# Reordering of the last pipeline turns across the PE, ACT, DVE and Pool queues, with earlier bias loads, in the attention + GRU kernel

A Trainium2 kernel in raw Bass, reviewed for correctness before it was run.

## The reference

~~~python
import numpy as np
import jax
import jax.numpy as jnp
def _softmax(x, axis=-1):
    return jax.nn.softmax(x, axis=axis)
def _gelu(x):
    return jax.nn.gelu(x, approximate=True)
def _silu(x):
    return jax.nn.silu(x)
def _sigmoid(x):
    return jax.nn.sigmoid(x)
def _layernorm(x, axis=-1, eps=1e-05):
    m = jnp.mean(x, axis=axis, keepdims=True)
    v = jnp.var(x, axis=axis, keepdims=True)
    return (x - m) / jnp.sqrt(v + eps)
def _scatter_add(tgt, idx, src, axis=0):
    return tgt.at[idx].add(src)
def _segment_sum(src, seg, n):
    return jax.ops.segment_sum(src, seg, n)
kernel_name = 'mk_cond_resid_d2_seqx_r8_08b205'
def setup_inputs(seed: int=0):
    np.random.seed(seed)
    _w = jnp.asarray
    def _rec_inputs():
        import jax
        import jax.numpy as jnp
        _rk = jax.random.key(seed)
        x = -0.0003929 + 0.9999 * jax.random.normal(jax.random.fold_in(_rk, 1), (128, 32, 256), jnp.float32)
        _lenS = 32 - jax.random.randint(jax.random.fold_in(_rk, 7), (128,), 0, max(1, 32 // 4) + 1, jnp.int32)
        _lenS2 = 32 - jax.random.randint(jax.random.fold_in(_rk, 8), (128,), 0, max(1, 32 // 4) + 1, jnp.int32)
        cond_2048 = 0.00782532 + 1.00527 * jax.random.normal(jax.random.fold_in(_rk, 11), (128, 256), jnp.float32)
        return (x, cond_2048)
    x, cond_2048 = _rec_inputs()
    def _L0_cond_setup():
        import jax, jax.numpy as jnp
        import numpy as np
        HEADS = 16
        EPS = 1e-06
        def _rms_norm(x, g):
            xf = x.astype(jnp.float32)
            y = xf * jax.lax.rsqrt(jnp.mean(xf * xf, axis=-1, keepdims=True) + EPS)
            return y.astype(x.dtype) * g
        key = jax.random.key(seed)
        ks = jax.random.split(key, 6)
        b, n, dim, emb_dim = (4, 256, 256, 256)
        d_head = dim // HEADS
        return {'x': jax.random.normal(ks[0], (b, n, dim), jnp.float32), 'emb': jax.random.normal(ks[1], (b, 1, emb_dim), jnp.float32), 'W_emb': jax.random.normal(ks[2], (emb_dim, 2 * dim), jnp.float32) * emb_dim ** (-0.5), 'b_emb': jnp.zeros((2 * dim,), jnp.float32), 'g_norm': jnp.ones((dim,), jnp.float32), 'W_qkv': jax.random.normal(ks[3], (dim, 3 * dim), jnp.float32) * dim ** (-0.5), 'g_q': jnp.ones((d_head,), jnp.float32), 'g_k': jnp.ones((d_head,), jnp.float32), 'W_out': jax.random.normal(ks[4], (dim, dim), jnp.float32) * dim ** (-0.5)}
    _L0_cond_all = _L0_cond_setup()
    _L0_cond_in = {k: v for k, v in _L0_cond_all.items() if k in ('W_emb', 'b_emb', 'g_norm', 'W_qkv', 'g_q', 'g_k', 'W_out')}
    del _L0_cond_all
    def _L1_cond_setup():
        import jax, jax.numpy as jnp
        import numpy as np
        B, T, D = (16, 128, 256)
        key = jax.random.key(seed)
        k0, k1, k2, k3 = jax.random.split(key, 4)
        scale = 1.0 / np.sqrt(D)
        return {'initial_state': jax.random.normal(k0, (B, D), jnp.float32), 'inputs': jax.random.normal(k1, (B, T, D), jnp.float32), 'W_ih': jax.random.normal(k2, (D, 3 * D), jnp.float32) * scale, 'W_hh': jax.random.normal(k3, (D, 3 * D), jnp.float32) * scale, 'b_ih': jnp.zeros((3 * D,), jnp.float32), 'b_hh': jnp.zeros((3 * D,), jnp.float32)}
    _L1_cond_all = _L1_cond_setup()
    _L1_cond_in = {k: v for k, v in _L1_cond_all.items() if k in ('W_ih', 'W_hh', 'b_ih', 'b_hh')}
    del _L1_cond_all
    return {'x': x, 'cond_2048': cond_2048, 'L0_cond_W_emb': _L0_cond_in['W_emb'], 'L0_cond_b_emb': _L0_cond_in['b_emb'], 'L0_cond_g_norm': _L0_cond_in['g_norm'], 'L0_cond_W_qkv': _L0_cond_in['W_qkv'], 'L0_cond_g_q': _L0_cond_in['g_q'], 'L0_cond_g_k': _L0_cond_in['g_k'], 'L0_cond_W_out': _L0_cond_in['W_out'], 'L1_cond_W_ih': _L1_cond_in['W_ih'], 'L1_cond_W_hh': _L1_cond_in['W_hh'], 'L1_cond_b_ih': _L1_cond_in['b_ih'], 'L1_cond_b_hh': _L1_cond_in['b_hh']}
def reference(x, cond_2048, L0_cond_W_emb, L0_cond_b_emb, L0_cond_g_norm, L0_cond_W_qkv, L0_cond_g_q, L0_cond_g_k, L0_cond_W_out, L1_cond_W_ih, L1_cond_W_hh, L1_cond_b_ih, L1_cond_b_hh):
    import jax
    import jax.numpy as jnp
    def _L0_cond_ref(x, emb, W_emb, b_emb, g_norm, W_qkv, g_q, g_k, W_out):
        import jax, jax.numpy as jnp
        import numpy as np
        HEADS = 16
        EPS = 1e-06
        def _rms_norm(x, g):
            xf = x.astype(jnp.float32)
            y = xf * jax.lax.rsqrt(jnp.mean(xf * xf, axis=-1, keepdims=True) + EPS)
            return y.astype(x.dtype) * g
        b, n, dim = x.shape
        h = HEADS
        d = dim // h
        scale_shift = emb @ W_emb + b_emb
        scale, shift = jnp.split(scale_shift, 2, axis=-1)
        xn = _rms_norm(x, g_norm) * (1.0 + scale) + shift
        qkv = xn @ W_qkv
        qkv = qkv.reshape(b, n, 3, h, d)
        q, k, v = jnp.moveaxis(qkv, 2, 0)
        q = jnp.swapaxes(q, 1, 2)
        k = jnp.swapaxes(k, 1, 2)
        v = jnp.swapaxes(v, 1, 2)
        q = _rms_norm(q, g_q)
        k = _rms_norm(k, g_k)
        logits = jnp.einsum('bhqd,bhkd->bhqk', q, k) * d ** (-0.5)
        attn = jax.nn.softmax(logits, axis=-1)
        o = jnp.einsum('bhqk,bhkd->bhqd', attn, v)
        o = jnp.swapaxes(o, 1, 2).reshape(b, n, dim)
        return o + o @ W_out
    def _L1_cond_ref(initial_state, inputs, W_ih, W_hh, b_ih, b_hh):
        import jax, jax.numpy as jnp
        import numpy as np
        B, T, D = (16, 128, 256)
        def cell(h, x):
            gi = x @ W_ih + b_ih
            gh = h @ W_hh + b_hh
            i_r, i_z, i_n = jnp.split(gi, 3, axis=-1)
            h_r, h_z, h_n = jnp.split(gh, 3, axis=-1)
            r = jax.nn.sigmoid(i_r + h_r)
            z = jax.nn.sigmoid(i_z + h_z)
            n = jnp.tanh(i_n + r * h_n)
            h_new = (1.0 - z) * n + z * h
            return (h_new, h_new)
        xs = jnp.swapaxes(inputs, 0, 1)
        _, hs = jax.lax.scan(cell, initial_state, xs)
        return jnp.swapaxes(hs, 0, 1)
    x = x + _L0_cond_ref(x, cond_2048[:, None, :], L0_cond_W_emb, L0_cond_b_emb, L0_cond_g_norm, L0_cond_W_qkv, L0_cond_g_q, L0_cond_g_k, L0_cond_W_out)
    x = x + _L1_cond_ref(cond_2048, x, L1_cond_W_ih, L1_cond_W_hh, L1_cond_b_ih, L1_cond_b_hh)
    return x
_drawn_inputs = setup_inputs
def setup_inputs(seed=0):
    import zlib
    import numpy as np
    out = dict(_drawn_inputs(seed))
    spreads = {'L0_cond_b_emb': (0.0, 0.1),
     'L0_cond_g_norm': (1.0, 0.2),
     'L0_cond_g_q': (1.0, 0.2),
     'L0_cond_g_k': (1.0, 0.2),
     'L1_cond_b_ih': (0.0, 0.318),
     'L1_cond_b_hh': (0.0, 0.46)}
    factors = {}
    for name, (base, spread) in spreads.items():
        noise = np.random.default_rng([zlib.crc32(name.encode()), seed]).standard_normal(out[name].shape)
        drawn = base * np.exp(spread * noise) if base else spread * noise
        out[name] = jnp.asarray(drawn.astype(out[name].dtype))
    for name, factor in factors.items():
        out[name] = (out[name] * factor).astype(out[name].dtype)
    return out
~~~

## The kernel before

This version passed the check below.

Parts that the change does not touch are left out, as marked.

~~~python
from contextlib import ExitStack
import concourse.bass as bass
from concourse import mybir
F32 = mybir.dt.float32
F32R = mybir.dt.float32r
ALU = mybir.AluOpType
ACT = mybir.ActivationFunctionType
AX_X = mybir.AxisListType.X
P = 128
B, T, D = 128, 32, 256
HEADS, DH = 16, 16
KC = D // P
GB = P // T
NG = B // GB
HC = HEADS // KC
PB = 32
NB = P // PB
KEY_STRIPS = ((0, 1), (1, 2), (3, 1))
BANK = 512
VW = DH + 1
RMS_EPS = 1e-6
SUM_SCALE_X = (4.0 / D) ** 0.5
SUM_SCALE_QK = (4.0 / DH) ** 0.5
LAG_QK = 3
PE_X2T, PE_V, PE_S, PE_PV, PE_QKT, PE_OUT, PE_XT, PE_QK = 11, 4, 7, 8, 5, 10, 2, 3
ACT_LN, ACT_V, ACT_X2T, ACT_QKT, ACT_EXP, ACT_SQX, ACT_SQK, ACT_OT, ACT_XN, ACT_XHAT = 1, 4, 11, 5, 7, 0, 3, 9, 2, 1
DVE_QKN, DVE_SS, DVE_OT, DVE_MAX, DVE_RCP, DVE_XMOD, DVE_RES, DVE_O, DVE_PT = 4, 3, 8, 6, 7, 1, 9, 7, 6
POOL_XN, POOL_KEYS, POOL_OT, POOL_XLO, POOL_NEWTON = 3, 6, 10, 3, 1
SP_V, SP_KEYS = 5, 6
UNROLL = 4
FIRST_INPUTS = 13
FIRST_NORMED = 4
FIRST_PAIR = 2
FIRST_LOOPED = 16
GATE_LOADS = 11
SHARED_VALUES = (3, 4)
FIRST_SPREAD = 7
def adaptive_attention_gru(
    nc: bass.Bass, x, cond, w_emb, b_emb, g_norm, w_qkv, g_q, g_k, w_out, w_ih, w_hh, b_ih, b_hh, out,
):
    ctx = ExitStack()
    with ctx:
        def sb(name, shape, dt=F32):
            return ctx.enter_context(nc.sbuf_tensor(name, shape, dt))
        def bank(name):
            return ctx.enter_context(nc.psum_tensor(name, [P, BANK], F32))
        def sem(name):
            return ctx.enter_context(nc.semaphore(name))
        ident = sb("ident", [P, P])
        stage_w = sb("stage_w", [P, KC, 3 * D])
        stage_wo = sb("stage_wo", [P, KC, D])
        w_emb_sb = sb("w_emb_sb", [P, KC, 2 * D])
        w_hh_sb = sb("w_hh_sb", [P, KC, 3 * D])
        wqkv_hi = sb("wqkv_hi", [P, KC, 3 * D], F32R)
        wqkv_lo = sb("wqkv_lo", [P, KC, 3 * D], F32R)
        wo_parts = sb("wo_parts", [P, 2, KC, D], F32R)
        wo_hi, wo_lo = wo_parts[:, 0, :, :], wo_parts[:, 1, :, :]
        pair_hi = wo_parts
        wih_hi = sb("wih_hi", [P, KC, 3 * D], F32R)
# ... lines 60 to 89 left out
        NS = 2 * HEADS + 1
# ... lines 91 to 101 left out
        KD, KM = 2 * 2 * 2 * D, 2 * 2 * D
# ... lines 103 to 130 left out
        p_s = ctx.enter_context(nc.psum_tensor("bank3", [P, 2 * BANK], F32))
        p_o = bank("bank5")
        p_qk2 = ctx.enter_context(nc.psum_tensor("bank6", [P, 2 * BANK], F32))
# ... lines 134 to 197 left out
        qkn_ready = sem("qkn_ready")
        v_ready = sem("v_ready")
        v_diag_ready = [sem(f"v_diag_ready{i}") for i in range(4)]
        qkT_ps = sem("qkT_ps")
# ... lines 202 to 246 left out
        def group(base, u, lag, count=NG):
            g = base + (u - lag)
            if isinstance(g, int) and not 0 <= g < count:
                return None
            return g
        def later(g, n):
            return not isinstance(g, int) or g >= n
        def spread(g, slot, parts):
            return (g - slot) * (8 * parts) + 16 * parts
# ... lines 256 to 265 left out
        def turn_is(base, u, number):
            return isinstance(base, int) and base + u == number
        def capped(g, n):
            return min(g + n, NG) if isinstance(g, int) else g + n
        def norm_item(base, u, lag):
            n = group(base, u, lag, NG + LAG_QK)
            return None if isinstance(n, int) and n < LAG_QK else n
        def norm_columns(n):
            return 0, (NS - 1 if isinstance(n, int) and not FIRST_NORMED <= n < NG else NS)
        rz_banks = [p.rearrange("p (c f) -> p c f", c=KC)[:, :, 0:2 * P] for p in (p_qk2[:, :], p_s[:, :])]
        n_banks = [p_qkT, p_o]
        hT_banks = [p_xTw[:, 0:P], p_vx2[:, 0:P]]
        def pair_index(base, n):
            return (base // 4) * 2 + n if isinstance(base, int) else turn[0] * 2 + n
        def has_pair(base, n):
            return not isinstance(base, int) or base // 2 + n < T // 2
        def x2T_pair(u):
            return x2T[:, :].rearrange("p (c u n) -> p c u n", c=KC, n=2 * B)[:, :, u, :]
# ... lines 284 to 297 left out
        def _(sp):
# ... lines 299 to 321 left out
            def place_values(v, slot):
                sp.wait_ge(v_ready, v + 1)
                for b in range(2 if isinstance(v, int) and v in SHARED_VALUES else GB):
                    rows = slice(T * b, T * b + T)
                    sp.dma_start(v_diag[rows, slot, b, :, :].rearrange("p h f -> p (h f)"),
                                 v_rows[rows, slot, :, :].rearrange("p h f -> p (h f)"))\
                      .then_inc(v_diag_ready[slot], 16)
            def place_keys(g, slot):
                sp.wait_ge(k_masked_ready, g + 1)
                strips = KEY_STRIPS[:-1] if isinstance(g, int) and g == NG - 1 else KEY_STRIPS
                for i, (first, count) in enumerate(strips):
                    rows = slice(PB * first, PB * (first + count))
# ... lines 334 to 336 left out
            def body(base, u):
# ... lines 338 to 345 left out
                v = group(base, u, SP_V)
                if v is not None and not (isinstance(v, int) and (v <= 2 or v >= NG - 3)):
                    place_values(v, (u - SP_V) % 4)
                v = group(base, u, SP_V + 1)
                if isinstance(v, int) and v >= NG - 3:
                    place_values(v, (u - SP_V - 1) % 4)
                if turn_is(base, u, SP_KEYS + 1):
# ... lines 353 to 361 left out
            def rows(q, s):
                store_rows(q * 4 + s, s)
                if later(q, 1) or s >= 2:
                    sp.wait_ge(out_done[(s + 2) % 4], 16 * q + (16 if s >= 2 else 0))
                    load_rows(q * 4 + s + 2, (s + 2) % 4)
            for t in range(4):
# ... lines 368 to 378 left out
            for s, done in enumerate(out_done):
                sp.wait_ge(done, 16 * (T // 4) + (16 if s == 3 else 0))
        @block.gpsimd
        def _(pool):
# ... lines 383 to 387 left out
            def mask_keys(k, slot):
                pool.wait_ge(qkT_ready, k + 1)
                if later(k, 2):
                    pool.wait_ge(k_diag_ready[slot], spread(k - 2, slot, len(KEY_STRIPS)))
                if isinstance(k, int) and k == 0:
                    pool.wait_ge(vec_ready, 3)
                pool.tensor_tensor(k_masked[:, slot, :, :],
# ... lines 395 to 397 left out
            def shift(g, slot):
                pool.wait_ge(xmod_ready, g + 1)
                if isinstance(g, int) and g == 0:
                    pool.wait_ge(mod_ready, 1)
                if later(g, 2):
# ... lines 403 to 435 left out
            def newton(n, nslot):
# ... lines 437 to 439 left out
                pool.tensor_tensor(a, y0, y0, ALU.mult).then_inc(newton_step, 1)
                pool.wait_ge(newton_step, (n - LAG_QK) * 3 + 1)
                pool.tensor_tensor(b, a, ss[:, nslot, lo:hi], ALU.mult).then_inc(newton_step, 1)
                pool.wait_ge(newton_step, (n - LAG_QK) * 3 + 2)
                pool.tensor_tensor(a, threes[:, lo:hi], b, ALU.subtract).then_inc(newton_step, 1)
                pool.wait_ge(newton_step, (n - LAG_QK) * 3 + 3)
                pool.tensor_tensor(rs[:, nslot, lo:hi], a, y0, ALU.mult).then_inc(rs_ready, 1)
            def body(base, u):
                g = group(base, u, POOL_XN)
                if g is not None:
                    shift(g, (u - POOL_XN) % 2)
                k = group(base, u, POOL_KEYS)
                if k is not None:
                    mask_keys(k, (u - POOL_KEYS) % 2)
                if turn_is(base, u, POOL_XLO + 1):
                    first_state()
                o = group(base, u, POOL_OT)
                if o is not None and not turn_is(base, u, NG - 1 + POOL_OT):
                    attention_low_part(o, (u - POOL_OT) % 2)
                g = group(base, u, POOL_XLO)
                if g is not None:
                    input_low_part(g, (u - POOL_XLO) % 2)
                n = norm_item(base, u, POOL_NEWTON)
                if n is not None:
                    newton(n, (u - POOL_NEWTON) % 2)
                if turn_is(base, u, NG + 5):
                    summed_biases()
                for i in range(2 * KC):
                    if turn_is(base, u, NG + (1, 3, 6, 6)[i]):
                        gate_weights(i // 2, i % 2)
                    if turn_is(base, u, NG + (5, 6, 7, 7)[i]):
                        state_weights(i // 2, i % 2)
            def state_weights(k, half):
                cols = slice(half * 3 * P, half * 3 * P + 3 * P)
                pool.wait_ge(whh_hi_ready, k + 1)
                pool.tensor_tensor(wqkv_lo[:, k, cols], w_hh_sb[:, k, cols], wqkv_hi[:, k, cols].bitcast(F32),
                                   ALU.subtract).then_inc(whh_lo_ready, 1)
            pool.memset(threes[:, :], 3.0).then_inc(threes_ready, 1)
            pool.memset(square_qk[:, :, DH:DH + 1], 4.0 * RMS_EPS).then_inc(eps_ready, 1)
            pool.memset(v_rows[:, :, :, DH:VW], 1.0).then_inc(ones_ready, 1)
            pool.memset(v_diag[:, :, :, :, :], 0.0).then_inc(ones_ready, 1)
            pool.wait_ge(threes_ready, 1)
            pool.wait_ge(ones_ready, 2)
            pool.wait_ge(qk_loaded[1], 16)
            pool.tensor_copy(wqkv_hi[:, 1, 0:2 * D], stage_w[:, 1, 0:2 * D]).then_inc(wqk_hi_ready[1], 1)
            pool.wait_ge(wqk_hi_ready[1], 1)
            pool.wait_ge(first_norm, 6)
            pool.tensor_tensor(wqkv_lo[:, 1, 0:2 * D], stage_w[:, 1, 0:2 * D], wqkv_hi[:, 1, 0:2 * D].bitcast(F32),
                               ALU.subtract).then_inc(wqk_ready, 1)
            pipeline(pool, body, NG - 1 + POOL_OT)
            pool.wait_ge(x2T_ready, NG)
            def high_pair(u, slot):
# ... lines 492 to 500 left out
            def step(base, s):
                t = base + s
                for c in range(KC):
                    pool.wait_ge(z_ready[c], t + 1)
                    pool.tensor_tensor(zh[:, c, :], z_g[:, c, :], h[:, (s + 3) % 4, c * P:c * P + P],
                                       ALU.mult).then_inc(zh_ready[c], 1)
                if isinstance(t, int) and t == T - 1:
                    return
                pool.wait_ge(h_ready[0], t + 1)
# ... lines 510 to 512 left out
                pair = (s + 3) // 2
                if later(t, 1) and has_pair(base, pair):
                    if s % 2 == 0:
                        low_pair(pair_index(base, pair), pair % 2)
                    else:
                        high_pair(pair_index(base, pair), pair % 2)
            gru_steps(pool, step)
        @block.scalar
        def _(act):
# ... lines 522 to 557 left out
            def second_norms():
                second = slice(FIRST_PAIR, FIRST_NORMED)
                act.wait_ge(ssx_ready, FIRST_NORMED)
                act.activation(norm_first[:, 2, second], norm_first[:, 0, second], ACT.Ln).then_inc(ln_ready, LAG_QK)
                act.wait_ge(ln_ready, LAG_QK)
                act.activation(norm_first[:, 3, second], norm_first[:, 2, second], ACT.Exp, scale=-0.5)\
                   .then_inc(rs0_ready, LAG_QK)
            def value_weights():
                act.wait_ge(wv_loaded, 16)
# ... lines 567 to 573 left out
            def place_values(v, first, last):
                act.wait_ge(v_ready, v + 1)
                for b in range(first, last):
                    rows = slice(T * b, T * b + T)
# ... lines 578 to 607 left out
            def roots(n, nslot):
                lo, hi = norm_columns(n)
                act.wait_ge(ssqk_ready, n - LAG_QK + 1)
                if hi == NS:
                    act.wait_ge(ssx_ready, n + 1)
# ... lines 613 to 616 left out
            def values(v, slot):
                act.wait_ge(v_ps, v + 1)
                if later(v, 4):
                    act.wait_ge(o_ps, v - 3)
                act.copy(v_rows[:, slot, :, 0:DH], p_v.rearrange("p (h d) -> p h d", h=HEADS)).then_inc(v_ready, 1)
            def result(d):
                act.wait_ge(x2T_ps, d + 1)
                act.copy(x2T[:, :].rearrange("p (c t g b) -> p c t g b", c=KC, t=T, b=GB)[:, :, :, d, :],
# ... lines 625 to 634 left out
            out_groups = out.rearrange("(g b) t d -> (b t) g d", b=GB)
            def store_results(o, slot):
                act.wait_ge(x2_ready, o + 1)
                groups = out_groups[:, bass.ds(o - 1, 2), :] if not isinstance(o, int) else out_groups[:, o - 1:o + 1, :]
                act.dma_start(groups, x2[:, slot - 1:slot + 1, :]).then_inc(x2_stored[slot // 2], 16)
            def queries_keys(g, slot):
                act.wait_ge(qkT_ps, g + 1)
                if later(g, 2):
# ... lines 643 to 648 left out
            def input_squares(n, nslot):
                if isinstance(n, int):
                    if n % 4 == 0:
                        act.wait_ge(x_loaded[n // 4], 16)
# ... lines 653 to 655 left out
                act.wait_ge(ssx_ready, n)
                if later(n, LAG_QK + 2):
                    act.wait_ge(rs_ready, n - LAG_QK - 1)
                act.sem_inc(square_x_free, 1)
                act.activation(square_x[:, :], x_in[:, n, :], ACT.Square, scale=SUM_SCALE_X,
                               accum_out=ss[:, nslot, NS - 1:NS]).then_inc(ssx_ready, 1)
            def query_key_squares(g, slot):
                act.wait_ge(qk_ps, g + 1)
                if isinstance(g, int) and g == 0:
                    act.wait_ge(eps_ready, 2)
                act.activation(square_qk[:, :, 0:DH], p_qk[slot][:, :].rearrange("p (h d) -> p h d", d=DH), ACT.Square,
# ... lines 667 to 673 left out
            def input_high_part(m, slot):
                act.wait_ge(xn_ready, m + 1)
                if later(m, 2):
                    act.wait_ge(v_ps, m - 1)
                act.copy(xn_hi[:, slot, :], xn[:, slot, :]).then_inc(xn_hi_ready, 1)
            def scaled_input(n, slot):
                first = isinstance(n, int) and n < FIRST_NORMED
                if first and n < FIRST_PAIR:
                    act.wait_ge(first_norm, 6)
                elif first:
                    act.wait_ge(second_norm, 4)
                else:
                    act.wait_ge(rs_ready, n - LAG_QK + 1)
                if later(n, 2):
                    act.wait_ge(xT_ps, n - 1)
                act.sem_inc(xhat_free, 1)
                act.activation(xhat[:, slot, :], x_in[:, n, 0:D], ACT.Copy,
                               scale=norm_first[:, 6, n:n + 1] if first else rs[:, slot, NS - 1:NS])\
                   .then_inc(xhat_ready, 1)
            def body(base, u):
                n = norm_item(base, u, ACT_LN)
                if n is not None:
                    roots(n, (u - ACT_LN) % 2)
                v = group(base, u, ACT_V)
                if v is not None:
                    values(v, (u - ACT_V) % 4)
                if turn_is(base, u, NG - 1 + ACT_X2T):
                    act.wait_ge(gates_clear[1], 1)
                    set_gates(1)
                    first_pair_columns()
                    last_pair_columns()
                d = group(base, u, ACT_X2T)
                if d is not None:
                    result(d)
                    if (u - ACT_X2T) % 2 == 1:
                        store_results(d, (u - ACT_X2T) % 4)
                g = group(base, u, ACT_QKT)
                if g is not None:
                    queries_keys(g, (u - ACT_QKT) % 2)
                g = group(base, u, ACT_EXP)
                if g is not None:
                    exponentials(g, (u - ACT_EXP) % 2)
                for c in range(KC):
                    if turn_is(base, u, NG + c):
                        gate_weights(c)
                n = group(base, u, ACT_SQX)
                if n is not None and later(n, FIRST_NORMED):
                    input_squares(n, (u - ACT_SQX) % 2)
                g = group(base, u, ACT_SQK)
                if g is not None:
                    query_key_squares(g, (u - ACT_SQK) % 2)
                g = group(base, u, ACT_OT)
                if g is not None:
                    attention_high_part(g, (u - ACT_OT) % 2)
                if turn_is(base, u, NG - 2 + ACT_OT):
                    act.preload_act_table(ACT.Sigmoid)
                m = group(base, u, ACT_XN)
                if m is not None:
                    input_high_part(m, (u - ACT_XN) % 2)
                n = group(base, u, ACT_XHAT)
                if n is not None and not turn_is(base, u, ACT_XHAT + 1):
                    scaled_input(n, (u - ACT_XHAT) % 2)
                if turn_is(base, u, ACT_XHAT):
                    shifts()
                    scaled_input(1, 1)
                    second_squares()
                for i in range(2 * KC):
                    if turn_is(base, u, GATE_LOADS + i):
                        load_gate_weights(i)
                if turn_is(base, u, ACT_XN):
                    second_norms()
                    value_weights()
                    first_state()
                for v in SHARED_VALUES:
                    if turn_is(base, u, v + ACT_V):
                        place_values(v, 2, GB)
                for i in range(4):
                    if turn_is(base, u, NG + i // 2):
                        load_bias(i)
                if turn_is(base, u, NG - 1 + ACT_QKT):
                    last_keys()
                for k in range(KC):
                    if turn_is(base, u, NG + ACT_V + k):
                        state_weights(k)
                if turn_is(base, u, NG - 3 + ACT_OT):
                    act.wait_ge(bias_ready, 1)
                    act.wait_ge(gates_clear[0], 1)
                    set_gates(0)
            pipeline(act, body, NG - 1 + ACT_X2T)
            def step(base, s):
                t = base + s
                e = s % 2
                if later(t, 1):
                    for c in range(KC):
                        act.wait_ge(hT_ps[c], t)
                        act.copy(hT_hi[:, c, :], hT_banks[c]).then_inc(hi_ready[c], 1)
                    if not (isinstance(t, int) and t == T - 1):
                        set_gates(1 - e)
                def reset_gate(c):
                    act.wait_ge(rz_ps[c], t + 1)
                    act.activation(r_g[:, c, :], rz_banks[e][:, c, 0:P], ACT.Sigmoid).then_inc(r_ready[c], 1)
# ... lines 775 to 789 left out
        def _(dve):
# ... lines 791 to 824 left out
            def second_norms():
                second = [norm_first[:, i, FIRST_PAIR:FIRST_NORMED] for i in range(7)]
                dve.wait_ge(rs0_ready, LAG_QK)
                dve.tensor_tensor(second[4], second[3], second[3], ALU.mult).then_inc(second_norm, 1)
                dve.wait_ge(second_norm, 1)
# ... lines 830 to 843 left out
            def output_weights():
# ... lines 845 to 853 left out
                dve.tensor_tensor(wo_lo[:, :, :], stage_wo[:, :, :], wo_hi[:, :, :].bitcast(F32),
                                  ALU.subtract).then_inc(wo_ready, 1)
            def normalized(g, slot, nslot):
                dve.wait_ge(rs_ready, g + 1)
                if later(g, 2):
# ... lines 859 to 892 left out
            def reciprocals(o, slot):
                dve.wait_ge(o_ps, o + 1)
                dve.reciprocal(inv_sum[:, slot, :], o_heads[:, :, DH]).then_inc(inv_ready, 1)
            def attention_output(o, slot):
                dve.wait_ge(inv_ready, o + 1)
                dve.tensor_tensor(o_sb[:, slot, :].rearrange("p (n d) -> p n d", d=DH), o_heads[:, :, 0:DH],
                                  inv_sum[:, slot, :].unsqueeze(2).broadcast_to([P, HEADS, DH]),
                                  ALU.mult).then_inc(o_ready, 1)
            def modulated(g, slot):
                dve.wait_ge(xT_ps, g + 1)
                if isinstance(g, int) and g == 0:
                    dve.wait_ge(scale_ready, 1)
                if later(g, 2):
                    dve.wait_ge(xn_ready, g - 1)
                dve.tensor_tensor(xmod[:, slot, :].rearrange("p (c b t) -> p c b t", c=KC, b=GB),
                                  p_xT.rearrange("p (c b t) -> p c b t", c=KC, b=GB),
                                  mod_scale[:, :, g, :].unsqueeze(3).broadcast_to([P, KC, GB, T]),
                                  ALU.mult).then_inc(xmod_ready, 1)
            def residual(o, slot):
                dve.wait_ge(w_ps, o + 1)
                if later(o, 4):
                    dve.wait_ge(x2T_ps, o - 3)
                    dve.wait_ge(x2_stored[slot // 2], (o - slot) * 4)
                dve.tensor_tensor(x2[:, slot, :], p_w, x_in[:, o, 0:D], ALU.add).then_inc(x2_ready, 1)
            def probs_transposed(g, slot):
                dve.wait_ge(probs_ready, g + 1)
                if later(g, 2):
                    dve.wait_ge(o_ps, g - 1)
                dve.transpose(probsT[:, slot, :, :].rearrange("p h q -> p (h q)"), logits[:, slot, :])\
                   .then_inc(probsT_ready, 1)
            def body(base, u):
                g = group(base, u, DVE_QKN)
                if g is not None:
                    normalized(g, (u - DVE_QKN) % 2, (u - DVE_QKN + LAG_QK) % 2)
                g = group(base, u, DVE_SS)
                if g is not None:
                    sums_of_squares(g, u % 2)
                o = group(base, u, DVE_OT)
                if o is not None:
                    attention_transposed(o, (u - DVE_OT) % 2)
                g = group(base, u, DVE_MAX)
                if g is not None:
                    maxima(g, (u - DVE_MAX) % 2)
                    shifted_scores(g, (u - DVE_MAX) % 2)
                o = group(base, u, DVE_RCP)
                if o is not None:
                    reciprocals(o, (u - DVE_RCP) % 2)
                g = group(base, u, DVE_XMOD)
                if g is not None:
                    modulated(g, (u - DVE_XMOD) % 2)
                last_attention = turn_is(base, u, NG - 1 + DVE_O)
                if last_attention:
                    attention_output(NG - 1, (u - DVE_O) % 2)
                o = group(base, u, DVE_RES)
                if o is not None:
                    residual(o, (u - DVE_RES) % 4)
                if turn_is(base, u, NG - 1 + DVE_OT):
                    last_low_part((u - DVE_OT) % 2)
                o = group(base, u, DVE_O)
                if o is not None and not last_attention:
                    attention_output(o, (u - DVE_O) % 2)
                g = group(base, u, DVE_PT)
                if g is not None:
                    probs_transposed(g, (u - DVE_PT) % 2)
                if turn_is(base, u, 0):
                    modulation()
                if turn_is(base, u, DVE_XMOD):
                    weights_and_gains()
                if turn_is(base, u, DVE_XMOD + 1):
                    second_norms()
                    value_weights()
                if turn_is(base, u, 5):
                    output_weights()
            pipeline(dve, body, NG - 1 + DVE_RES)
            def first_pair_low(columns, done):
                dve.tensor_tensor(pair_columns(pair_lo[:, 0, :, :])[:, :, :, columns],
                                  pair_columns(x2T_pair(0))[:, :, :, columns],
                                  pair_columns(pair_hi[:, 0, :, :].bitcast(F32))[:, :, :, columns],
                                  ALU.subtract).then_inc(done, 1)
            dve.wait_ge(first_pair_hi, 1)
            first_pair_low(slice(0, B - GB), first_pair_lo)
            dve.wait_ge(x2T_ready, NG)
            dve.wait_ge(pair_hi_ready, 1)
            first_pair_low(slice(B - GB, B), pair_lo_ready)
            def step(base, s):
                t = base + s
                e = s % 2
                hn, xn_gate = n_banks[e][:, 0:D], n_banks[e][:, D:2 * D]
                last = isinstance(t, int) and t == T - 1
                def cols(c):
                    return slice(c * P, c * P + P)
# ... lines 984 to 996 left out
                def new_state(c):
                    dve.wait_ge(zn_ready[c], t + 1)
                    dve.wait_ge(zh_ready[c], t + 1)
                    if c == 0 and later(t, 4):
                        dve.wait_ge(y_ready, t - 3)
                    dve.tensor_tensor(h[:, s, cols(c)], zh[:, c, :], zn[:, c, :], ALU.subtract)\
# ... lines 1003 to 1030 left out
        def _(pe):
            def products(dst, hi, lo, whi, wlo, start=True):
                terms = [(a[c], w[c]) for c in range(KC) for a, w in ((hi, whi), (hi, wlo), (lo, whi))]
                for i, (a, w) in enumerate(terms):
                    last = pe.matmul(dst, a, w, start=start and i == 0, stop=i == len(terms) - 1,
                                     skip_group_check=True)
                return last
# ... lines 1038 to 1071 left out
            def state_block(e, block):
                return n_banks[e][:, 0:D] if block == "n" else rz_banks[e][:, block, :]
            def input_block(e, block):
                return n_banks[e][:, D:2 * D] if block == "n" else rz_banks[e][:, block, :]
            def state_high(e, block, k):
                add_product(state_block(e, block), hT_hi[:, k, :], wqkv_hi, k, block)
# ... lines 1078 to 1102 left out
            def query_key_products(g, slot):
                if isinstance(g, int) and g == 0:
                    first_query_key_products()
                    return
# ... lines 1107 to 1117 left out
                        pe.wait_ge(wv_ready, 1)
                    for c in range(KC):
                        last = pe.matmul(p_v, x_part[:, 0, c * P:c * P + P], w_part[:, c, 2 * D:3 * D],
                                         start=i + c == 0, stop=i + c == len(terms), skip_group_check=True)
                last.then_inc(v_ps, 1)
            def value_projection(g, slot):
                if isinstance(g, int) and g == 0:
                    first_value_projection()
                    return
                if later(g, 1):
                    pe.wait_ge(v_ready, g)
                hi, lo = projection_input(slot)
                products(p_v, hi, lo, [wqkv_hi[:, c, 2 * D:3 * D] for c in range(KC)],
                         [wqkv_lo[:, c, 2 * D:3 * D] for c in range(KC)]).then_inc(v_ps, 1)
            def input_transposes(g, slot):
                pe.wait_ge(xhat_ready, g + 1)
                if later(g, 1):
                    pe.wait_ge(xmod_ready, g)
                for c in range(KC):
                    last = pe.transpose(p_xT[:, c * P:c * P + P], xhat[:, slot, c * P:c * P + P], ident[:, :])
                last.then_inc(xT_ps, 1)
            def result_transposes(d, slot):
                pe.wait_ge(x2_ready, d + 1)
                pe.wait_ge(v_ready, capped(d, PE_X2T - PE_V))
                if later(d, 1):
                    pe.wait_ge(x2T_ready, d)
                for c in range(KC):
                    last = pe.transpose(p_x2T[:, c * P:c * P + P], x2[:, slot, c * P:c * P + P], ident[:, :])
                last.then_inc(x2T_ps, 1)
            def query_key_transposes(g, slot):
                pe.wait_ge(qkn_ready, g + 1)
                if later(g, 1):
                    pe.wait_ge(qkT_ready, g)
                for m in range(2 * KC):
                    last = pe.transpose(p_qkT[:, m * P:m * P + P], qkn[:, slot, m * P:m * P + P], ident[:, :])
                last.then_inc(qkT_ps, 1)
            def scores(g, slot):
                pe.wait_ge(k_diag_ready[slot], spread(g, slot, len(KEY_STRIPS)))
                if later(g, 1):
                    pe.wait_ge(logits_ready, g)
                pe.sem_inc(scores_clear, 1)
                for c in range(KC):
                    for b in range(GB):
                        for i in range(2):
                            rows = slice(2 * PB * i, 2 * PB * i + 2 * PB)
                            last = pe.matmul(s_tiles[i][T * b:T * b + T, c * P:c * P + P]
                                             .rearrange("p (r n k) -> p n r k", r=2, k=T),
# ... lines 1165 to 1177 left out
                        dst = p_o[32 * j:32 * j + 32, 0:GB * HEADS // 4 * VW]\
                            .rearrange("p (b n f) -> p b n f", b=GB, f=VW)[:, :, hq, :]
                        last = pe.matmul(dst, probsT[:, slot, column, :], v_diag[:, place, :, head, :],
                                         start=True, stop=True)
                last.then_inc(o_ps, 1)
            def output_projection(g, slot):
                if isinstance(g, int) and g == NG - 1:
                    pe.wait_ge(last_low, 1)
                else:
                    pe.wait_ge(oT_lo_ready, g + 1)
                pe.wait_ge(xmod_ready, capped(g, PE_OUT - PE_XT))
                if isinstance(g, int) and g == 0:
                    pe.wait_ge(wo_ready, 1)
                if later(g, 1):
                    pe.wait_ge(x2_ready, g)
                products(p_w, [oT_hi[:, slot, c * P:c * P + P] for c in range(KC)],
                         [oT_lo[:, slot, c * P:c * P + P] for c in range(KC)],
                         [wo_hi[:, c, :] for c in range(KC)], [wo_lo[:, c, :] for c in range(KC)])\
                    .then_inc(w_ps, 1)
            def body(base, u):
                if turn_is(base, u, PE_QK):
                    keep_busy(p_qk[1], 5)
                d = group(base, u, PE_X2T)
                if d is not None:
                    result_transposes(d, (u - PE_X2T) % 4)
                g = group(base, u, PE_V)
                if g is not None:
                    value_projection(g, (u - PE_V) % 2)
                if turn_is(base, u, NG - 1 + PE_QKT):
                    query_key_transposes(NG - 1, (u - PE_QKT) % 2)
                g = group(base, u, PE_S)
                if g is not None:
                    scores(g, (u - PE_S) % 2)
                if turn_is(base, u, NG - 2 + PE_QKT):
                    query_key_transposes(NG - 2, (u - PE_QKT) % 2)
                g = group(base, u, PE_PV)
                if g is not None:
                    attention_products(g, (u - PE_PV) % 2, (u - PE_PV) % 4)
                g = group(base, u, PE_QKT)
                if g is not None and not (isinstance(g, int) and g >= NG - 2):
                    query_key_transposes(g, (u - PE_QKT) % 2)
                if turn_is(base, u, NG - 1 + PE_OUT):
                    pe.wait_ge(logits_ready, NG)
                    pe.wait_ge(o_ready, NG)
                    clear_gates(1).then_inc(gates_clear[1], 1)
                g = group(base, u, PE_OUT)
                if g is not None:
                    output_projection(g, (u - PE_OUT) % 2)
                g = group(base, u, PE_XT)
                if g is not None:
                    input_transposes(g, (u - PE_XT) % 2)
                if turn_is(base, u, PE_QK):
                    keep_busy(p_qk[1], 9)
                g = group(base, u, PE_QK)
                if g is not None:
                    query_key_products(g, (u - PE_QK) % 2)
                if turn_is(base, u, NG - 1 + PE_QKT):
                    pe.wait_ge(qkn_ready, NG - 1)
                    unread_products([rz_banks[0][:, 0, :]], 6)
                if turn_is(base, u, NG + PE_QKT):
                    pe.wait_ge(qkn_ready, NG)
                    pe.wait_ge(qkT_ready, NG)
                    unread_products([rz_banks[0][:, 0, :], rz_banks[0][:, 1, :]], 3)
                    clear_gates(0).then_inc(gates_clear[0], 1)
                if turn_is(base, u, NG + 2 + PE_QKT):
                    pe.wait_ge(rz_set, 1)
                    pe.wait_ge(n_set, 1)
                    for k in range(KC):
                        pe.wait_ge(lo_ready[k], 1)
                        for block in blocks:
                            state_low(0, block, k)
                if turn_is(base, u, NG + 3 + PE_QKT):
                    state_high_terms(wqkv_hi)
                if turn_is(base, u, NG + 4 + PE_QKT):
                    pe.wait_ge(whh_lo_ready, 4)
                    state_high_terms(wqkv_lo)
            blocks = (0, "n", 1)
            def state_high_terms(weights):
                for k in range(KC):
                    for block in blocks:
                        add_product(state_block(0, block), hT_hi[:, k, :], weights, k, block)
            pipeline(pe, body, NG - 1 + PE_X2T)
            unread_products([p_xTw[:, 0:D]], 4)
            pe.wait_ge(first_pair_hi, 1)
# ... lines 1262 to 1273 left out
            def step(base, s):
                t = base + s
                e, pair_slot = s % 2, s // 2
                if isinstance(t, int) and t == 0:
                    return
                def turned(c):
# ... lines 1280 to 1308 left out
_INS = ['x', 'cond_2048', 'L0_cond_W_emb', 'L0_cond_b_emb', 'L0_cond_g_norm', 'L0_cond_W_qkv', 'L0_cond_g_q',
        'L0_cond_g_k', 'L0_cond_W_out', 'L1_cond_W_ih', 'L1_cond_W_hh', 'L1_cond_b_ih', 'L1_cond_b_hh']
_OUTS = [((B, T, D), 'float32')]
def kernel(**inputs):
# ... lines 1313 to 1318 left out
    for name in _INS:
        a = _np.ascontiguousarray(inputs[name])
        arrays[f"in_{name}_dram"] = a
        args.append(nc.dram_tensor(f"in_{name}_dram", a.shape, _mybir.dt.from_np(a.dtype), kind="ExternalInput").ap())
    for i, (shape, dtype) in enumerate(_OUTS):
        dt = _mybir.dt.from_np(_np.dtype(dtype))
        args.append(nc.dram_tensor(f"out_{i}_dram", shape, dt, kind="ExternalOutput").ap())
# ... lines 1326 to 1329 left out
~~~

## The change

The change shortens the drain of the attention pipeline before the GRU starts. In the closing turns it moves work on the critical path (the last query/key normalisations, transposes and evacuations, the attention outputs and the probability transposes) ahead of work that can wait, such as result transposes and residuals. `LATE_RESULTS` and `LAST_TURNS` name the groups and turns in which the late order applies. Bias loads move into the early unrolled turns, so that they do not sit in the busy tail, and one Pool weight split moves later.

~~~diff
--- before.py
+++ after.py
@@ -32,8 +32,10 @@
 FIRST_NORMED = 4
 FIRST_PAIR = 2
 FIRST_LOOPED = 16
 GATE_LOADS = 11
+LATE_RESULTS = range(24, 28)
+LAST_TURNS = range(34, 40)
 SHARED_VALUES = (3, 4)
 FIRST_SPREAD = 7
 def adaptive_attention_gru(
     nc: bass.Bass, x, cond, w_emb, b_emb, g_norm, w_qkv, g_q, g_k, w_out, w_ih, w_hh, b_ih, b_hh, out,
@@ -464,9 +466,9 @@
                     newton(n, (u - POOL_NEWTON) % 2)
                 if turn_is(base, u, NG + 5):
                     summed_biases()
                 for i in range(2 * KC):
-                    if turn_is(base, u, NG + (1, 3, 6, 6)[i]):
+                    if turn_is(base, u, NG + (1, 5, 6, 6)[i]):
                         gate_weights(i // 2, i % 2)
                     if turn_is(base, u, NG + (5, 6, 7, 7)[i]):
                         state_weights(i // 2, i % 2)
             def state_weights(k, half):
@@ -693,8 +695,10 @@
             def body(base, u):
                 n = norm_item(base, u, ACT_LN)
                 if n is not None:
                     roots(n, (u - ACT_LN) % 2)
+                if turn_is(base, u, NG - 2 + ACT_QKT):
+                    queries_keys(NG - 2, (u - ACT_QKT) % 2)
                 v = group(base, u, ACT_V)
                 if v is not None:
                     values(v, (u - ACT_V) % 4)
                 if turn_is(base, u, NG - 1 + ACT_X2T):
@@ -702,14 +706,15 @@
                     set_gates(1)
                     first_pair_columns()
                     last_pair_columns()
                 d = group(base, u, ACT_X2T)
-                if d is not None:
+                late_result = isinstance(d, int) and d in LATE_RESULTS
+                if d is not None and not late_result:
                     result(d)
                     if (u - ACT_X2T) % 2 == 1:
                         store_results(d, (u - ACT_X2T) % 4)
                 g = group(base, u, ACT_QKT)
-                if g is not None:
+                if g is not None and not turn_is(base, u, NG - 2 + ACT_QKT):
                     queries_keys(g, (u - ACT_QKT) % 2)
                 g = group(base, u, ACT_EXP)
                 if g is not None:
                     exponentials(g, (u - ACT_EXP) % 2)
@@ -724,8 +729,12 @@
                     query_key_squares(g, (u - ACT_SQK) % 2)
                 g = group(base, u, ACT_OT)
                 if g is not None:
                     attention_high_part(g, (u - ACT_OT) % 2)
+                if late_result:
+                    result(d)
+                    if (u - ACT_X2T) % 2 == 1:
+                        store_results(d, (u - ACT_X2T) % 4)
                 if turn_is(base, u, NG - 2 + ACT_OT):
                     act.preload_act_table(ACT.Sigmoid)
                 m = group(base, u, ACT_XN)
                 if m is not None:
@@ -747,9 +756,9 @@
                 for v in SHARED_VALUES:
                     if turn_is(base, u, v + ACT_V):
                         place_values(v, 2, GB)
                 for i in range(4):
-                    if turn_is(base, u, NG + i // 2):
+                    if turn_is(base, u, GATE_LOADS + 1 + i):
                         load_bias(i)
                 if turn_is(base, u, NG - 1 + ACT_QKT):
                     last_keys()
                 for k in range(KC):
@@ -921,9 +930,9 @@
                 dve.transpose(probsT[:, slot, :, :].rearrange("p h q -> p (h q)"), logits[:, slot, :])\
                    .then_inc(probsT_ready, 1)
             def body(base, u):
                 g = group(base, u, DVE_QKN)
-                if g is not None:
+                if g is not None and not turn_is(base, u, NG - 1 + DVE_QKN):
                     normalized(g, (u - DVE_QKN) % 2, (u - DVE_QKN + LAG_QK) % 2)
                 g = group(base, u, DVE_SS)
                 if g is not None:
                     sums_of_squares(g, u % 2)
@@ -933,27 +942,32 @@
                 g = group(base, u, DVE_MAX)
                 if g is not None:
                     maxima(g, (u - DVE_MAX) % 2)
                     shifted_scores(g, (u - DVE_MAX) % 2)
+                if turn_is(base, u, NG - 2 + DVE_QKN):
+                    normalized(NG - 1, (NG - 1) % 2, (NG - 1 + LAG_QK) % 2)
                 o = group(base, u, DVE_RCP)
                 if o is not None:
                     reciprocals(o, (u - DVE_RCP) % 2)
                 g = group(base, u, DVE_XMOD)
                 if g is not None:
                     modulated(g, (u - DVE_XMOD) % 2)
-                last_attention = turn_is(base, u, NG - 1 + DVE_O)
-                if last_attention:
-                    attention_output(NG - 1, (u - DVE_O) % 2)
+                late_residual = isinstance(base, int) and base + u in LAST_TURNS
+                g = group(base, u, DVE_PT)
+                if late_residual:
+                    attention_output(base + u - DVE_O, (u - DVE_O) % 2)
+                    if g is not None:
+                        probs_transposed(g, (u - DVE_PT) % 2)
                 o = group(base, u, DVE_RES)
                 if o is not None:
                     residual(o, (u - DVE_RES) % 4)
                 if turn_is(base, u, NG - 1 + DVE_OT):
                     last_low_part((u - DVE_OT) % 2)
                 o = group(base, u, DVE_O)
-                if o is not None and not last_attention:
+                if o is not None and not late_residual:
                     attention_output(o, (u - DVE_O) % 2)
                 g = group(base, u, DVE_PT)
-                if g is not None:
+                if g is not None and not late_residual:
                     probs_transposed(g, (u - DVE_PT) % 2)
                 if turn_is(base, u, 0):
                     modulation()
                 if turn_is(base, u, DVE_XMOD):
@@ -1137,9 +1151,9 @@
                     last = pe.transpose(p_xT[:, c * P:c * P + P], xhat[:, slot, c * P:c * P + P], ident[:, :])
                 last.then_inc(xT_ps, 1)
             def result_transposes(d, slot):
                 pe.wait_ge(x2_ready, d + 1)
-                pe.wait_ge(v_ready, capped(d, PE_X2T - PE_V))
+                pe.wait_ge(v_ready, capped(d, PE_X2T - PE_V + (1 if isinstance(d, int) and d in LATE_RESULTS else 0)))
                 if later(d, 1):
                     pe.wait_ge(x2T_ready, d)
                 for c in range(KC):
                     last = pe.transpose(p_x2T[:, c * P:c * P + P], x2[:, slot, c * P:c * P + P], ident[:, :])
@@ -1197,20 +1211,21 @@
             def body(base, u):
                 if turn_is(base, u, PE_QK):
                     keep_busy(p_qk[1], 5)
                 d = group(base, u, PE_X2T)
-                if d is not None:
+                late_result = isinstance(d, int) and d in LATE_RESULTS
+                if d is not None and not late_result:
                     result_transposes(d, (u - PE_X2T) % 4)
                 g = group(base, u, PE_V)
                 if g is not None:
                     value_projection(g, (u - PE_V) % 2)
+                if turn_is(base, u, NG - 2 + PE_QKT):
+                    query_key_transposes(NG - 2, (u - PE_QKT) % 2)
+                g = group(base, u, PE_S)
+                if g is not None:
+                    scores(g, (u - PE_S) % 2)
                 if turn_is(base, u, NG - 1 + PE_QKT):
                     query_key_transposes(NG - 1, (u - PE_QKT) % 2)
-                g = group(base, u, PE_S)
-                if g is not None:
-                    scores(g, (u - PE_S) % 2)
-                if turn_is(base, u, NG - 2 + PE_QKT):
-                    query_key_transposes(NG - 2, (u - PE_QKT) % 2)
                 g = group(base, u, PE_PV)
                 if g is not None:
                     attention_products(g, (u - PE_PV) % 2, (u - PE_PV) % 4)
                 g = group(base, u, PE_QKT)
@@ -1230,8 +1245,10 @@
                     keep_busy(p_qk[1], 9)
                 g = group(base, u, PE_QK)
                 if g is not None:
                     query_key_products(g, (u - PE_QK) % 2)
+                if late_result:
+                    result_transposes(d, (u - PE_X2T) % 4)
                 if turn_is(base, u, NG - 1 + PE_QKT):
                     pe.wait_ge(qkn_ready, NG - 1)
                     unread_products([rz_banks[0][:, 0, :]], 6)
                 if turn_is(base, u, NG + PE_QKT):
~~~

## The check

The check is the build for the chip, then a run in the instruction-level simulator with its race detector on. The run must end, and the outputs must be finite and agree with the reference within bounds. The ways it can end:

A. it passes
B. a data race: two accesses to the same memory (SBUF, PSUM or DRAM) that nothing orders, a PSUM bank conflict among them
C. a semaphore race: a wait that different increments can meet, or an increment or clear that is not ordered with a wait and can change what the wait sees
D. deadlock or hang: instructions wait on each other for ever, whether the build finds the cycle, the simulator stops, or the run times out
E. NaN or inf turns up in an output or on the way
F. wrong values: finite, but they differ from the reference by more than the check allows
G. a read of memory that was never written or still holds another tile's data, or an access out of bounds
H. the build refuses the kernel: no space, an operand or instruction that the hardware rules do not allow, or a check of the builder such as low-precision accumulation
I. the chip stops the program with an error

## The review, before the run

Numbers used: `GB` = 128/32 = 4 and `NG` = 32. An item of lag L runs at turn g + L. Turns from 32 on must have an integer `base`, because `turn_is` serves them.

**DVE tail order (least trust).** The new code is `late_residual = isinstance(base, int) and base + u in LAST_TURNS`, followed by `attention_output(base + u - DVE_O, ...)`.
- `LAST_TURNS = range(34, 40)` is turns 34 to 39, and `DVE_O` is 7. The calls are therefore for groups 27, 28, 29, 30, 31 and **32**.
- The old path went through `group(base, u, DVE_O)`, which returns None at 32. The new call has no such guard. The neighbouring `probs_transposed` keeps its `if g is not None`.
- Turn 39 does run: `pipeline(dve, body, NG - 1 + DVE_RES)` reaches turn 40, and `residual(30)` belongs to turn 39.
- `attention_output(32)` begins with `dve.wait_ge(inv_ready, o + 1)`, which is 33. The visible increment is in `reciprocals`, one per group through the guarded `group(base, u, DVE_RCP)`, so the total is 32. The wait cannot be met.
- DVE stops before `residual(30)`, so `x2_ready` stays at 30. PE stops at turn 41 in `result_transposes(30)`, which waits for 31. ACT then waits for `x2T_ps` 31, and Pool and DVE never see `x2T_ready` reach `NG`.

**Early `normalized(31)` at DVE turn 34.** It needs `rs_ready` 32, from Pool `newton(34)`. That follows ACT `roots(34)`, which needs `ssqk_ready` 32. `sums_of_squares(31)` precedes it in the same DVE turn, and ACT, PE and Pool can finish turn 34 without it. No cycle. The `qkn_ready` count stays 32.

**Query/key transposes and evacuation.** PE issues `query_key_transposes(30)` at turn 35 before `scores(28)`, and 31 at turn 36 after `scores(29)`. ACT runs `queries_keys(30)` at the front of turn 35. `qkT_ps` and `qkT_ready` stay in group order with no duplicates. PE's `qkn_ready` waits of 31 and 32 before the gate banks are reused still hold.

**Probability transpose before residual.** At DVE turn 34, `probs_transposed(28)` needs ACT `exponentials(28)` at turn 35. That needs the shifted scores from earlier in the same DVE turn, and nothing from `residual(25)`. Safe.

**Late result transposes, d = 24 to 27 (turns 35 to 38).** PE and ACT use the same set, so `x2T_ps` and `x2T_ready` stay in order. The raised cap makes d = 24 wait for `v_ready` 32, which is needed because `value_projection(31)` now precedes it.

The reverse direction is doubtful. `p_v` and `p_x2T` appear to share the bank behind `p_vx2`. Formerly `result_transposes(24)`, with its wait on `x2T_ready` 24, came before `value_projection(31)`. Now that projection waits only for `v_ready` 31, which ACT signals just before `result(23)` reads the bank. No visible edge orders that read against the write. The Trainium skill's "PSUM — Partial Sum Buffer" says different engines on one bank and quadrant collide even at disjoint columns. In time the read should finish well before, since PE has most of turn 34 left to issue. A detector that judges whole banks by ordering alone could report it before the hang.

**Bias loads.** These move from turns 32 and 33 to 12 through 15, all inside the unrolled first 16. The destination is not shown, so reuse of a live buffer cannot be excluded. The count is still four, and the consumer is still Pool at turn 37.

**Pool split.** `gate_weights(0, 1)` moves from turn 35 to 37, still before `(1, 0)` at 38, so the order of increments is kept. Its visible input from ACT is produced at turn 32. Safe.

**Build, shapes, numerics.** Slots are taken modulo 2, so even the group-32 call has legal addresses and would build. No arithmetic changed.

Chances: A 3%, B 19%, C 2%, D 71%, E 1%, F 2%, G 1%, H 1%, I 0%.
Forecast: D

## The result

The version failed with a data race.

~~~text
PsumBankConflict: PSUM bank conflict (core 0): PE WRITE(bank1) and the earlier Activation READ(bank1) both use PSUM bank 1, partitions 0-31, and nothing orders them: the earlier instruction is Activation instruction #364 and engine PE is only synchronized with Activation instructions through #363. Two engines may not access one 2048-byte PSUM bank within the same 32-partition quadrant at the same time, reads included and whether or not their bytes overlap (here partitions 0-127 on Activation and 0-127 on PE): the bank is one single-ported RAM per partition and the hardware does not arbitrate. On trn2 the NEFF runs to completion and NRT reports TRAINIUM_NC_ERROR_TYPE_PSUM_COLLISION (NRT_EXEC_COMPLETED_WITH_ERR, code 1004), a colliding read can return corrupted data and a colliding Activation or DVE write is mostly dropped; measured for every pairing of a PE write, an Activation read or write and a DVE read or write in one block, clean across quadrants and across banks. Order the two with a semaphore wait, or put them on different banks. (neuron-cc's scheduler fences such pairs, in a pass concourse does not run; Tile serializes the accesses to each PSUM bank.)
Prior Instruction I-1776 : ACT TensorCopy wait:S[x2T_ps]>=24 out=[dt.float32@x2T_set+92:[[8192, 128], [128, 64], [1, 4]]] in=[dt.float32@bank1_set:[[512, 128], [128, 2], [1, 32], [32, 4]]]  update:S[x2T_ready]++1
Current Instruction I-4421 :  PE Matmult wait:S[v_ready]>=31 out=[dt.float32@bank1_set+256:[[512, 128], [1, 256]]] in=[dt.float32r@wqkv_hi_set+512:[[1536, 128], [1, 256]], dt.float32r@xn_hi_set+256:[[512, 128], [1, 128]]] start_tensor_calc=True stop_tensor_calc=False tile_size=(128, 128) tile_position=(0, 0) 
~~~

## The repair

A later version passed the same check. Against the failing version:

~~~diff
--- before.py
+++ after.py
@@ -28,19 +28,19 @@
 POOL_XN, POOL_KEYS, POOL_OT, POOL_XLO, POOL_NEWTON = 3, 6, 10, 3, 1
 SP_V, SP_KEYS = 5, 6
 UNROLL = 4
 FIRST_INPUTS = 13
 FIRST_NORMED = 4
 FIRST_PAIR = 2
 FIRST_LOOPED = 16
 GATE_LOADS = 11
 LATE_RESULTS = range(24, 28)
-LAST_TURNS = range(34, 40)
+LAST_TURNS = range(34, 39)
 SHARED_VALUES = (3, 4)
 FIRST_SPREAD = 7
 def adaptive_attention_gru(
     nc: bass.Bass, x, cond, w_emb, b_emb, g_norm, w_qkv, g_q, g_k, w_out, w_ih, w_hh, b_ih, b_hh, out,
 ):
     ctx = ExitStack()
     with ctx:
         def sb(name, shape, dt=F32):
             return ctx.enter_context(nc.sbuf_tensor(name, shape, dt))
@@ -1134,18 +1134,20 @@
                         last = pe.matmul(p_v, x_part[:, 0, c * P:c * P + P], w_part[:, c, 2 * D:3 * D],
                                          start=i + c == 0, stop=i + c == len(terms), skip_group_check=True)
                 last.then_inc(v_ps, 1)
             def value_projection(g, slot):
                 if isinstance(g, int) and g == 0:
                     first_value_projection()
                     return
                 if later(g, 1):
                     pe.wait_ge(v_ready, g)
+                if isinstance(g, int) and g == NG - 1:
+                    pe.wait_ge(x2T_ready, LATE_RESULTS[0])
                 hi, lo = projection_input(slot)
                 products(p_v, hi, lo, [wqkv_hi[:, c, 2 * D:3 * D] for c in range(KC)],
                          [wqkv_lo[:, c, 2 * D:3 * D] for c in range(KC)]).then_inc(v_ps, 1)
             def input_transposes(g, slot):
                 pe.wait_ge(xhat_ready, g + 1)
                 if later(g, 1):
                     pe.wait_ge(xmod_ready, g)
                 for c in range(KC):
                     last = pe.transpose(p_xT[:, c * P:c * P + P], xhat[:, slot, c * P:c * P + P], ident[:, :])
~~~

## Which parts matter

Each of these was run through the same check:

- only the part of the repair at lines 37 to 37 (from `LAST_TURNS = range(34, 40)`) of the failing version: failed with a data race, as before
- only the part of the repair at lines 1143 to 1143 (from `hi, lo = projection_input(slot)`) of the failing version: deadlocked ("DeadlockException: Deadlock detected! / simulate(): machine quiescent with 9 timeline(s) still parked — deadlock: /   core 0 I-1865: parked on SemWait { wait: SyncWait { sync_type: semaphore, id: 202, ant_name: Some("x2T_ps"), wait_mode: sem_ge_imm, wait_value: Some(31), wait_reg: None }, receive_overhead_ns: 8 }")

## Why

**The fault.** The change moves the result transposes of groups 24 to 27 to near the end of PE's turn, behind the value projection:

`late_result = isinstance(d, int) and d in LATE_RESULTS`
`if d is not None and not late_result:`

That call did more than transpose. It also ordered the value projection that follows it in the same turn.

**The bank.** The message shows ACT reading bank1 from offset 0, and PE writing the same bank at offset 256. The transposed results and `p_v` therefore share bank 1.

**Counting the two instructions.**
- The ACT instruction waits for `S[x2T_ps]>=24`. In `result(d)` the wait is `x2T_ps, d + 1`, so d = 23, which runs at turn 23 + 11 = 34. Its output offset of 92 is 23 × 4, which agrees.
- The PE matmul waits for `S[v_ready]>=31`. In `value_projection(g)` the wait is `v_ready, g`, so g = 31, which runs at turn 31 + 4 = 35.

**The order before the change.** PE's turn 35 began with `result_transposes(24)`. It contains `pe.wait_ge(x2T_ready, d)` with d = 24, and `result(23)` is what brings that semaphore to 24. The projection stood behind it in PE's queue, so the read was finished first.

**The order after the change.** `value_projection(31)` comes first, with only `v_ready` 31 visible. ACT's turn 34 runs `values(30)`, which raises `v_ready` to 31, and then `result(23)`. PE therefore knows of the instruction just before the read. This fits the message that PE is "only synchronized with Activation instructions through #363" while the reader is #364.

Only one value projection is exposed. At turn 34, `result_transposes(23)` is still early. At turns 36 to 38 there is no value projection left, because `NG` is 32. The raised cap in `result_transposes` guards the other direction, with `v_ready` 32 before `result_transposes(24)` writes.

**The repair.** The added lines put the lost edge back:

`if isinstance(g, int) and g == NG - 1:`
`pe.wait_ge(x2T_ready, LATE_RESULTS[0])`

`LATE_RESULTS[0]` is 24, the same value that used to protect this write. This is a cure: PE waits until the read has completed.

**A second fault behind it.** The run with only this wait deadlocks, so the race had hidden a hang.
- With `LAST_TURNS = range(34, 40)`, turn 39 calls `attention_output(39 - 7)`, which is group 32. It waits for `inv_ready` 33, while the visible increments, one per group, end at 32.
- In DVE's code that call stands before `residual(30)` of the same turn. The residual never runs and `x2_ready` stays at 30.
- PE's `result_transposes(30)` at turn 41 needs 31. ACT's `result(30)` then waits for `x2T_ps` 31, which fits the printed parked wait value.

The repair's `range(34, 39)` stops at group 31 and removes this. It has no part in the race: alone it leaves the data race as before. The two parts cure separate faults, and the check passes only with both.

The moved bias loads, the Pool split, the early `normalized(NG - 1)` and the ACT reordering stay unchanged in the passing version.

**Not settled.** Only one of the nine parked waits is printed, so DVE's wait on `inv_ready` 33 comes from the code and not from the message. No run shows whether the read and the write overlapped in time.

## On a chip

It can do harm: nothing orders the PE write after the ACT read, and if they overlap the Trainium skill's "PSUM — Partial Sum Buffer" says the run ends with status 1004 and the read mostly returns wrong data, although the columns differ. Whether they would overlap in time is not shown. The second fault needs no luck: by the code, DVE would wait for ever there as well.

## The review in hindsight

The review named the cause and chose another letter. It found that `result_transposes(24)` with its wait on `x2T_ready` 24 used to precede `value_projection(31)`. It also wrote: "No visible edge orders that read against the write." That is the reported race, with the right groups.

What went wrong is the weight given to "In time the read should finish well before, since PE has most of turn 34 left to issue." No run shows that sentence to be false, and the next one allowed that a detector judging by ordering alone could report the pair before the hang. The forecast still let expected timing discount a missing order, although the check's race detector asks whether anything orders the two accesses. The review also had the sequence in hand: the race lies at turn 35 and the hang begins at DVE's turn 39, so an unordered pair would be reported first.

The shared bank was called only apparent, since its definition is left out. The visible `pe.wait_ge(v_ready, capped(d, PE_X2T - PE_V))` in `result_transposes`, and the raised cap, made it close to certain. The transposes read `x2`, not the values whose copies out of PSUM that wait counts.

The hang itself was real and correctly derived. The run with only the added wait deadlocked with a wait on `x2T_ps` for 31, as the review predicted.

## What to carry to other kernels

When a block moves later in an engine's queue, list the waits inside it and ask which instructions behind it relied on them; a wait in one function may be the only guard for another that writes the same PSUM bank. Check a shared bank in both directions, since guarding the moved writer says nothing about the writer that now runs first. Judge a race by semaphore edges and not by expected timing. When two faults are found, place them in execution order before saying which is reported first, and repair both.
